# A change to a kernel

A Trainium2 kernel in raw Bass. Each change is traced through the code before it is run; then its result is given, and at the end why.

## The inputs

From the reference program:

~~~python
kernel_name = 'mk_sandwich_d2_jaxref_r8_1e5724'
~~~

The reference program's inputs, by name, type and shape:

~~~text
L0_attn_x: float32 [4, 1024, 256]
L0_attn_W: float32 [256, 768]
L0_attn_b: float32 [768]
L0_ffn_gate_W_packed: int32 [2048, 128]
L0_ffn_gate_scales: float32 [2048, 8]
L0_ffn_up_W_packed: int32 [2048, 128]
L0_ffn_up_scales: float32 [2048, 8]
L0_ffn_down_W_packed: int32 [256, 1024]
L0_ffn_down_scales: float32 [256, 64]
L1_attn_Wq: float32 [256, 256]
L1_attn_Wk: float32 [256, 256]
L1_attn_Wv: float32 [256, 256]
L1_attn_Wu: float32 [256, 256]
L1_attn_Wo: float32 [256, 256]
L1_ffn_gate_w: float32 [8, 256]
L1_ffn_gate_b: float32 [8]
L1_ffn_bias: float32 [8]
L1_ffn_w1: float32 [8, 176, 256]
L1_ffn_b1: float32 [8, 176]
L1_ffn_w2: float32 [8, 256, 176]
L1_ffn_b2: float32 [8, 256]
~~~

## The kernel

This version passes the check below. Parts that the changes do not touch are left out, as marked.

~~~python
from contextlib import ExitStack
import concourse.bass as bass
from concourse import mybir
ALU = mybir.AluOpType
ACT = mybir.ActivationFunctionType
AX_X = mybir.AxisListType.X
F32 = mybir.dt.float32
F32R = mybir.dt.float32r
I32 = mybir.dt.int32
U32 = mybir.dt.uint32
FP8 = mybir.dt.float8e4
P = 128
D = 256
KC = D // P
B = 4
TOK = 4 * 1024
NT = TOK // P
GT = 4
GW = GT * P
NG = NT // GT
ST = NT // B
MLP = 2048
FC = MLP // P
E, EH = 8, 176
MH = E * EH
MC = MH // P
HD = 16
# ... lines 28 to 30 left out
NEWTON = 3
HEAD_OPS = 3 + 3 * NEWTON
E_BASE = 2.718281828459045
FP8_UNIT = 64.0
FRONT0 = {"A": 0, "B": NG, "C": 2 * NG, "D": 3 * NG}
UPDATE0 = {"B": 0, "C": 2 * NG, "D": 3 * NG}
G0, U0, G1, U1, O0, O1, T0, T1 = range(8)
# ... lines 38 to 45 left out
def build_program(nc, x_in, wqkv, bqkv, packed, scales, wl1, wo, w1, b1, w2, b2, gate_w, gate_b, gate_bias,
                  ident_in, mask_in, sel_in, out):
    with ExitStack() as ctx:
        def place(name, shape, dt, at):
            at = (at + 31) // 32 * 32
            size = 4
            for n in shape[1:]:
                size *= n
            assert at + size <= nc.sbuf_usable_end, (name, at + size)
            return nc.alloc_sbuf_tensor_at(name, shape, dt, offset=at), at + size
        top = nc.sbuf_base
        x, top = place("x", [P, NT, D], F32, top)
# ... lines 58 to 62 left out
        xh, xl = (xh0, xh1), (xl0, xl1)
# ... lines 64 to 80 left out
        b1s, region_q = place("b1s", [P, MC], F32, top)
        qT, region_w = place("qT", [P, KC, TOK], F32, region_q)
        wch, at = place("wch", [P, KC, 4 * D], F32R, region_q)
        wcl, at = place("wcl", [P, KC, 4 * D], F32R, at)
        woh, at = place("woh", [P, KC, D], F32R, at)
        wol, at = place("wol", [P, KC, D], F32R, at)
        wcraw, at = place("wcraw", [P, KC, 5 * D], F32, region_w - KC * 5 * D * 4)
        assert at <= region_w
        sel, at = place("sel", [2 * E, MH], F32, region_q)
        selr, at = place("selr", [2 * E, MH], F32R, at)
        assert at <= region_q + 2 * KC * 4 * D * 4
        gw, at = place("gw", [P, KC, E], F32, region_w - KC * 5 * D * 4)
        gwh, at = place("gwh", [P, KC, E], F32R, at)
        gwl, at = place("gwl", [P, KC, E], F32R, at)
        gb, at = place("gb", [P, 2, E], F32, at)
        gbs, at = place("gbs", [P, E], F32, at)
        b2s, at = place("b2s", [2 * E, D], F32, at)
        b2h, at = place("b2h", [2 * E, D], F32R, at)
        b2l, at = place("b2l", [2 * E, D], F32R, at)
        score, at = place("score", [P, GT, E], F32, at)
        best, at = place("best", [P, GT, 8], F32, at)
        besti, at = place("besti", [P, GT, 8], U32, at)
        bestf, at = place("bestf", [P, GT, 8], F32, at)
        iota, at = place("iota", [P, E], F32, at)
        gap, at = place("gap", [P, GT], F32, at)
        ebase, at = place("ebase", [P, GT], F32, at)
        second, at = place("second", [P, GT], F32, at)
        denom, at = place("denom", [P, GT], F32, at)
        gate1, at = place("gate1", [P, GT], F32, at)
        gate2, at = place("gate2", [P, GT], F32, at)
        pick1, at = place("pick1", [P, GT, E], F32, at)
        pick2, at = place("pick2", [P, GT, E], F32, at)
        comb, at = place("comb", [P, GT, 2 * E], F32R, at)
        combT0, at = place("combT0", [2 * E, GW], F32R, at)
        combT1, at = place("combT1", [2 * E, GW], F32R, at)
        combT = (combT0, combT1)
        assert at <= region_w
        wah, at = place("wah", [P, KC, 3 * D], F32R, region_w)
        wal, region_f = place("wal", [P, KC, 3 * D], F32R, at)
        hid0, at = place("hid0", [P, GW], F32, region_w)
        hid1, at = place("hid1", [P, GW], F32, at)
        hh0, at = place("hh0", [P, GW], F32R, at)
        hh1, at = place("hh1", [P, GW], F32R, at)
        hl0, at = place("hl0", [P, GW], F32R, at)
        hl1, at = place("hl1", [P, GW], F32R, at)
        assert at <= region_f
        hid, hh, hl = (hid0, hid1), (hh0, hh1), (hl0, hl1)
        wfh, at = place("wfh", [P, DQ, 3, 2, P], F32R, region_f)
        wfl, region_s = place("wfl", [P, DQ, 3, 2, P], F32R, at)
        last_steps = 2 * 3 * 2 * P * 4
        rT_first, _ = place("rT_first", [P, KC, GW], F32, region_f + DQ * 3 * 2 * P * 4 - last_steps)
        ry_first, _ = place("ry_first", [P, GT, D], F32, region_s - last_steps)
        waraw, _ = place("waraw", [P, KC, 3 * D], F32, region_s - KC * 3 * D * 4)
        qh, at = place("qh", [P, KC, ST * P], F32R, region_f)
        ql, at = place("ql", [P, KC, ST * P], F32R, at)
        kvh0, at = place("kvh0", [P, 2 * D], F32R, at)
        kvh1, at = place("kvh1", [P, 2 * D], F32R, at)
        kvl0, at = place("kvl0", [P, 2 * D], F32R, at)
        kvl1, at = place("kvl1", [P, 2 * D], F32R, at)
        kvh, kvl = (kvh0, kvh1), (kvl0, kvl1)
        us, at = place("us", [P, NT, D], F32, at)
        obuf, at = place("obuf", [P, ST, D], F32, at)
        sq, at = place("sq", [P, GT, D], F32, at)
        oh, at = place("oh", [P, KC, GW], F32R, at)
        ol, at = place("ol", [P, KC, GW], F32R, at)
        state, at = place("state", [P, KC, P], F32, at)
        stateh, at = place("stateh", [P, KC, P], F32R, at)
        statel, at = place("statel", [P, KC, P], F32R, at)
        mask, at = place("mask", [P, P], F32, at)
        hsum, at = place("hsum", [P, ST * NH], F32, at)
        hrstd, at = place("hrstd", [P, ST * NH], F32, at)
        hwork, at = place("hwork", [P, ST * NH], F32, at)
        w1raw_at = region_s - KC * MH * 4
        assert at <= w1raw_at
        w1raw, _ = place("w1raw", [P, KC, MH], F32, w1raw_at)
        w2raw, _ = place("w2raw", [P, MC, D], F32, region_w)
        w1h, at = place("w1h", [P, KC, MH], F32R, region_f)
        w1l, at = place("w1l", [P, KC, MH], F32R, at)
        w2h, at = place("w2h", [P, MC, D], F32R, at)
        w2l, at = place("w2l", [P, MC, D], F32R, at)
        assert at <= w1raw_at
        pk0, at = place("pk0", [P, 3, P], I32, region_s)
        pk1, at = place("pk1", [P, 3, P], I32, at)
        sc0, at = place("sc0", [P, 3, P], F32, at)
        sc1, at = place("sc1", [P, 3, P], F32, at)
        pk, sc = (pk0, pk1), (sc0, sc1)
        code, at = place("code", [P, 3, P], I32, at)
        field, at = place("field", [P, 3, P], I32, at)
        ksb, at = place("ksb", [P, GW], F32, at)
        weight, at = place("weight", [P, 3, 2, P], F32, at)
        rT, at = place("rT", [P, KC, GW], F32, region_s)
        ry, at = place("ry", [P, GT, D], F32, at)
        ps = ctx.enter_context(nc.psum_tensor("ps", [P, 8, GW], F32))
        def token_major(bank):
            return ps[:, bank:bank + 2, :].rearrange("p b (t c) -> p (b t) c", t=2)
        tok_banks = token_major(T0)
        names = ("w1_hi w1_lo w2_hi w2_lo sel_hi rt_hi rt_lo sel_raw u_neg "
# ... lines 178 to 180 left out
                 "u_turned u_stats u_mv u_var u_rstd u_nm u_normed u_added u_scaled "
# ... lines 182 to 191 left out
        S = {n: ctx.enter_context(nc.semaphore(n)) for n in names}
# ... lines 193 to 220 left out
        def _(sp):
# ... lines 222 to 254 left out
            sp.dma_start(mask[:], mask_in).then_inc(S["consts"], 16)
# ... lines 256 to 258 left out
            sp.dma_start(gw[:], gate_w).then_inc(S["wd_raw"], 16)
            sp.dma_start(gb[:, 0, :], gate_b.unsqueeze(0).to_broadcast([P, E])).then_inc(S["wd_raw"], 16)
            sp.dma_start(gb[:, 1, :], gate_bias.unsqueeze(0).to_broadcast([P, E])).then_inc(S["wd_raw"], 16)
            sp.dma_start(b2s[0:E, :], b2).then_inc(S["wd_raw"], 16)
            sp.dma_start(b2s[E:2 * E, :], b2).then_inc(S["wd_raw"], 16)
            sp.wait_ge(S["c_q"], NG * KC)
            sp.dma_start(sel[:], sel_in).then_inc(S["sel_raw"], 16)
            def store(b):
                for half in range(2):
                    g = b * 2 + half
                    sp.wait_ge(S["u_added"], g + (UPDATE0["D"] + 1))
# ... lines 270 to 274 left out
        def _(pe):
            def product(dst, terms, start=True, stop=True, group_check=True):
                n = len(terms)
                for k, (ah, al, bh, bl) in enumerate(terms):
                    pe.matmul(dst, ah, bl, start=start and k == 0, stop=False, skip_group_check=not group_check)
                    pe.matmul(dst, ah, bh, start=False, stop=False, skip_group_check=not group_check)
                    last = pe.matmul(dst, al, bh, start=False, stop=stop and k == n - 1,
                                     skip_group_check=not group_check)
                return last
            def front(F, updates):
                if not (isinstance(updates, int) and updates == 0):
                    pe.wait_ge(S["u_normed"], updates)
                if not (isinstance(F, int) and F == 0):
                    pe.wait_ge(S["f_lo"], F * 2)
                pe.wait_ge(S["f_xn"], F + 1)
                for k in range(KC):
                    for t in range(GT):
                        last = pe.transpose(ps[:, T0 + k, t * P:(t + 1) * P], xn[:, t, k * P:(k + 1) * P], ident[:])
                last.then_inc(S["f_turned"], 1)
            def update_turn(updates, fronts, src=rT):
# ... lines 295 to 300 left out
                last.then_inc(S["u_turned"], 1)
# ... lines 302 to 370 left out
            def mlp_down(half, c, slot):
                for m in range(KC):
                    step = c // 2 * 2 + m
                    last = product(ps[:, O0 + m, :], [(wfh[:, step, 2, c % 2, :], wfl[:, step, 2, c % 2, :],
                                                       hh[slot][:], hl[slot][:])], start=c == 0, stop=c == FC - 1)
                return last
            def mlp_slot(g, half, c, left, prev):
                if c == 3 and prev is None:
                    pe.wait_ge(S["dq_lo"], CREDIT + DQ)
                if c == 1 and prev is not None:
                    result_turn("B", prev)
                if c == 5 and left > 0:
                    attention_turn(g + 1)
                if c == 10:
                    front(g + (FRONT0["B"] + 1), g * 2 + 2 if left > 0 else 2 * NG - 1)
            front_ready(FRONT0["B"])
            pe.wait_ge(S["dq_lo"], CREDIT + DQ - 2)
            run_groups(pe, LEAD["B"], FC, *hidden_layer("B", FC, mlp_pre, mlp_down, mlp_slot))
            def kv_u(g, half, t):
                tk = slice(t * P, (t + 1) * P)
                product(ps[:, 2 + t % 2, :], [(xh[half][:, k, tk], xl[half][:, k, tk], wch[:, k, D:3 * D],
# ... lines 392 to 394 left out
                elif not (isinstance(g, int) and g == 0):
                    pe.wait_ge(S["c_qlo"], g * KC + (t + 1 - KC))
                product(ps[:, t % 2, 0:D], [(xh[half][:, k, tk], xl[half][:, k, tk], wch[:, k, 3 * D:4 * D],
                                             wcl[:, k, 3 * D:4 * D]) for k in range(KC)]).then_inc(S["c_u"], 1)
            def q_projection(g, half):
                for m in range(KC):
                    pe.wait_ge(S["c_ucopied"], g * GT + (m + 3))
                    cols = slice(m * P, (m + 1) * P)
                    product(ps[:, m, :], [(wch[:, k, cols], wcl[:, k, cols], xh[half][:, k, :], xl[half][:, k, :])
                                          for k in range(KC)]).then_inc(S["c_q"], 1)
            def accumulate(b, g, half, t):
                pe.wait_ge(S["c_kvlo"], g * GT + (t + 1))
                first, final = half == 0 and t == 0, half == 1 and t == GT - 1
                if first and not (isinstance(b, int) and b == 0):
                    pe.wait_ge(S["c_masked"], b)
                for m in range(KC):
                    kc, vc = slice(m * P, (m + 1) * P), slice(D + m * P, D + (m + 1) * P)
                    last = product(ps[:, O0, m * P:(m + 1) * P],
                                   [(kvh[t % 2][:, kc], kvl[t % 2][:, kc], kvh[t % 2][:, vc], kvl[t % 2][:, vc])],
# ... lines 414 to 427 stand in the diff
            def output_turn(h, half, bank=T0):
                pe.wait_ge(S["c_gated"], h + 1)
                for k in range(KC):
                    for t in range(GT):
                        last = pe.transpose(ps[:, bank + k, t * P:(t + 1) * P],
                                            obuf[:, half * GT + t, k * P:(k + 1) * P], ident[:])
                last.then_inc(S["o_turned"], 1)
            def output_product(h, bank=T0):
                pe.wait_ge(S["o_hi"], h * 2 + 2)
                pe.wait_ge(S["o_lo"], CREDIT + h * 2 + 2)
                for t in range(GT):
                    tk = slice(t * P, (t + 1) * P)
                    last = product(token_major(bank)[:, t, :], [(oh[:, k, tk], ol[:, k, tk], woh[:, k, :], wol[:, k, :])
                                                                for k in range(KC)])
                last.then_inc(S["u_turned"], 1)
            def step(b, g, half, seq=None, h=None):
                first = isinstance(g, int) and g == 0
                front_ready(g + FRONT0["C"])
                kv_u(g, half, 0)
                if first:
# ... lines 448 to 450 left out
                if seq is not None:
                    attend(seq, 0)
                if not first:
                    front(g + (FRONT0["C"] + 1), g + (UPDATE0["C"] - 3) if h is not None else UPDATE0["C"])
                kv_u(g, half, 2)
                accumulate(b, g, half, 1)
                if seq is not None:
                    attend(seq, 1)
                if h is not None:
                    pe.wait_ge(S["f_lo"], g * 2 + (FRONT0["C"] * 2 + 4))
                    output_turn(h, 1 - half)
                kv_u(g, half, 3)
                if first:
                    front(FRONT0["C"] + 1, UPDATE0["C"])
                accumulate(b, g, half, 2)
                if seq is not None:
                    attend(seq, 2)
                if h is not None:
                    output_product(h)
                if seq is not None:
                    attend(seq, 3)
# ... lines 472 to 480 left out
                step(b + 1, b * 2 + 2, 0, seq=b, h=b * 2 - 1)
            sequences(pe, 1, B - 2, phase_c)
            step(B - 1, NG - 1, 1, h=NG - 4)
            def router(F, half, bank=T0):
                front_ready(F)
                for t in range(GT):
                    tk = slice(t * P, (t + 1) * P)
                    last = product(ps[:, bank, t * E:(t + 1) * E], [(xh[half][:, k, tk], xl[half][:, k, tk],
                                                                     gwh[:, k, :], gwl[:, k, :]) for k in range(KC)])
                last.then_inc(S["r_scores"], 1)
            def router_turn(g, bank=T1):
                pe.wait_ge(S["r_comb"], g + 1)
# ... lines 493 to 515 stand in the diff
                cols = slice(c * P, (c + 1) * P)
                product(ps[:, bank, :], [(w1h[:, k, cols], w1l[:, k, cols], xh[half][:, k, :], xl[half][:, k, :])
                                         for k in range(KC)]).then_inc(S["pre_ready"], 1)
                pe.matmul(ps[:, bank + 1, :], selr[:, cols], combT[half][:], start=True, stop=True) \
                    .then_inc(S["up_ready"], 1)
            def expert_down(half, c, slot):
                for m in range(KC):
                    cols = slice(m * P, (m + 1) * P)
                    if c == 0:
                        pe.matmul(ps[:, O0 + m, :], b2l[:, cols], combT[half][:], start=True, stop=False)
                        pe.matmul(ps[:, O0 + m, :], b2h[:, cols], combT[half][:], start=False, stop=False)
                    last = product(ps[:, O0 + m, :], [(w2h[:, c, cols], w2l[:, c, cols], hh[slot][:], hl[slot][:])],
                                   start=False, stop=c == MC - 1)
                return last
            def expert_slot(g, half, c, left, prev):
                if c == 0 and left > 0 and prev is not None:
                    front(g + (FRONT0["D"] + 1), g + (UPDATE0["D"] - 1))
                if c == 2 and left > 0:
                    if prev is None:
                        pe.wait_ge(S["u_normed"], UPDATE0["D"])
# ... lines 536 to 538 left out
                if c == 5 and prev is not None:
                    if left > 0:
                        pe.wait_ge(S["r_copied"], g + 2)
                    result_turn("D", prev, left == 0)
            pe.wait_ge(S["u_normed"], UPDATE0["D"] - 1)
            pe.wait_ge(S["sel_hi"], 1)
            pe.wait_ge(S["w2_lo"], MC)
            pe.wait_ge(S["r_copied"], 1)
            run_groups(pe, LEAD["D"], MC, *hidden_layer("D", MC, expert_pre, expert_down, expert_slot))
            result_turn("D", NG - 1, True)
        @block.scalar
        def _(act):
            def front(F, half):
                act.wait_ge(S["f_turned"], F + 1)
                for k in range(KC):
                    act.activation(xh[half][:, k, :], ps[:, T0 + k, :], ACT.Copy).then_inc(S["f_hi"], 1)
            def update(n, bank=T0, dst=ry):
                act.wait_ge(S["u_rstd"], n + 1)
                act.wait_ge(S["u_nm"], n + 1)
                act.wait_ge(S["u_added"], n)
                for t in range(GT):
                    last = act.activation(dst[:, t, :], token_major(bank)[:, t, :], ACT.Identity,
                                          bias=unm[:, t:t + 1], scale=urstd[:, t:t + 1])
                last.then_inc(S["u_normed"], 1)
# ... lines 563 to 566 left out
            act.activation(wah[:], waraw[:], ACT.Copy).then_inc(S["wa_hi"], 1)
# ... lines 568 to 601 left out
            def copy_acc(g, phase, n):
                scale = FP8_UNIT * FP8_UNIT if phase == "B" else 1.0
                act.wait_ge(S["down_done"], g * FC + FC if phase == "B" else g * MC + (NG * FC + MC))
                act.wait_ge(S["u_turned"], n)
                for m in range(KC):
                    act.activation(rT[:, m, :], ps[:, O0 + m, :], ACT.Copy, scale=scale).then_inc(S["acc_copied"], 1)
            def hidden_layer(phase, chunks, func, bias, scale, slot_work):
                n0 = 0 if phase == "B" else NG * FC
                def chunk(g, half, c, left):
# ... lines 611 to 617 left out
                    act.activation(hh[par][:], hid[par][:], ACT.Copy).then_inc(S["hid_hi"], 1)
                return (lambda: None), chunk, slot_work
            def mlp_slot(g, half, c, left, prev):
                if c == 0 and prev is not None:
                    copy_acc(prev, "B", prev * 2 + 2)
                if c == 4 and prev is not None:
                    update(prev * 2 + 2)
                if c == 8 and left > 0:
                    update(in_attention_update(g + 1))
                if c == 12:
                    front(g + (FRONT0["B"] + 1), 1 - half)
                if c == 14 and left == 0:
                    act.wait_ge(S["wc_raw"], 32)
                    act.activation(wch[:], wcraw[:, :, 0:4 * D], ACT.Copy).then_inc(S["wc_hi"], 1)
                    act.activation(woh[:], wcraw[:, :, 4 * D:5 * D], ACT.Copy).then_inc(S["wc_hi"], 1)
            act.preload_act_table(ACT.Gelu_apprx_tanh)
            run_groups(act, LEAD["B"], FC, *hidden_layer("B", FC, ACT.Gelu_apprx_tanh, lambda c: 0.0, FP8_UNIT, mlp_slot))
            copy_acc(NG - 1, "B", 2 * NG - 1)
            act.preload_act_table(ACT.Silu)
            def kv_u(g, t):
                act.wait_ge(S["c_kv"], g * GT + (t + 1))
                act.activation(kvh[t % 2][:, 0:D], ps[:, 2 + t % 2, 0:D], ACT.Relu)
                act.activation(kvh[t % 2][:, D:2 * D], ps[:, 2 + t % 2, D:2 * D], ACT.Copy).then_inc(S["c_kvhi"], 1)
# ... lines 641 to 644 left out
                for m in range(KC):
                    act.wait_ge(S["c_q"], g * KC + (m + 1))
                    act.activation(qh[:, m, half * GW:(half + 1) * GW], ps[:, m, :], ACT.Relu).then_inc(S["c_qhi"], 1)
            def output_hi(h, bank=T0):
# ... lines 649 to 657 stand in the diff
                elif not (isinstance(b, int) and b == 0):
                    act.wait_ge(S["c_hsum"], b * 2)
                act.activation(sq[:, pair % 2 * 2:pair % 2 * 2 + 2, :], o, ACT.Square).then_inc(S["c_ocopied"], 1)
            def step(g, half, seq=None, h=None):
                first = isinstance(g, int) and g == 0
                kv_u(g, 0)
                kv_u(g, 1)
                if seq is not None:
                    attend(seq, 0)
                if first:
                    update(2 * NG - 1)
                else:
                    front(g + (FRONT0["C"] + 1), 1 - half)
                kv_u(g, 2)
                if seq is not None:
                    attend(seq, 1)
                if h is not None:
                    output_hi(h)
                kv_u(g, 3)
                if first:
                    front(FRONT0["C"] + 1, 1)
                if seq is not None:
                    attend(seq, 2)
                    attend(seq, 3)
                q_hi(g, half)
                if h is not None:
                    update(h + UPDATE0["C"])
# ... lines 685 to 692 left out
            def gates(g, half, bank=T1):
                act.wait_ge(S["r_turned"], g + 1)
                act.activation(combT[half][:], ps[0:2 * E, bank, :], ACT.Copy).then_inc(S["r_copied"], 1)
            def expert_slot(g, half, c, left, prev):
                if c == 0 and prev is not None:
                    copy_acc(prev, "D", prev + UPDATE0["D"])
                if c == 2 and left > 0 and prev is not None:
                    front(g + (FRONT0["D"] + 1), 1 - half)
                if c == 6 and left > 0:
                    gates(g + 1, 1 - half)
                if c == 8 and prev is not None:
                    update(prev + UPDATE0["D"])
                if prev is None and isinstance(g, int) and g == 0:
                    split_next(c)
            def w1_hi(c):
                cols = slice(c * P, (c + 1) * P)
                act.activation(w1h[:, :, cols], w1raw[:, :, cols], ACT.Copy).then_inc(S["w1_hi"], 1)
            def w2_hi(c):
                act.activation(w2h[:, c, :], w2raw[:, c, :], ACT.Copy).then_inc(S["w2_hi"], 1)
# ... lines 712 to 739 stand in the diff
        @block.vector
        def _(dve):
            dve.memset(neghalf[:], -0.5).then_inc(S["half_ready"], 1)
            dve.sem_inc(S["v_done"], CREDIT)
# ... lines 744 to 755 left out
            def front_norm(F, g, between=lambda t: None):
                dve.wait_ge(S["f_rstd"], F + 1)
                dve.wait_ge(S["f_turned"], F)
                for t in range(GT):
                    last = dve.tensor_scalar(xn[:, t, :], x[:, bass.ds(g * GT + t, 1), :].rearrange("p o c -> p (o c)"),
                                             fmv[:, t, 0:1], frstd[:, t:t + 1], ALU.subtract, ALU.mult)
                    between(t)
                last.then_inc(S["f_xn"], 1)
            def front_lo(F, half):
                for k in range(KC):
                    dve.wait_ge(S["f_hi"], F * 2 + (k + 1))
                    dve.tensor_tensor(xl[half][:, k, :], ps[:, T0 + k, :], xh[half][:, k, :].bitcast(F32),
                                      ALU.subtract).then_inc(S["f_lo"], 1)
            def update_stats(n, bank=T0):
                dve.wait_ge(S["u_turned"], n + 1)
                apart(dve)
                for t in range(GT):
                    last = dve.bn_stats(ustats[:, t, :], token_major(bank)[:, t, :])
                last.then_inc(S["u_stats"], 1)
                dve.wait_ge(S["u_stats"], n + 1)
                if not (isinstance(n, int) and n == 0):
                    dve.wait_ge(S["u_nm"], n)
                apart(dve)
                for t in range(GT):
                    last = dve.bn_aggr(umv[:, t, :], ustats[:, t, :])
                last.then_inc(S["u_mv"], 1)
            def scale(g, n, dst=rT):
                dve.wait_ge(S["u_turned"], n)
# ... lines 784 to 787 left out
            def column_totals(b0, b1):
# ... lines 789 to 792 left out
                dve.tensor_tensor(coltot[:, b0:b1], sums[:, :, 0, :], sums[:, :, 1, :], ALU.add).then_inc(S["col_tot"], 1)
# ... lines 794 to 808 left out
            dve.tensor_tensor(wal[:], waraw[:], wah[:].bitcast(F32), ALU.subtract).then_inc(S["wa_lo"], 1)
# ... lines 810 to 877 left out
            def mlp_slot(g, half, c, left, prev):
# ... lines 879 to 899 left out
                if c == 14 and left == 0:
                    front_norm(FRONT0["C"] + 1, 1)
                if c == 15 and left == 0:
                    dve.wait_ge(S["wc_hi"], 2)
                    dve.tensor_tensor(wcl[:], wcraw[:, :, 0:4 * D], wch[:].bitcast(F32), ALU.subtract) \
                        .then_inc(S["wc_lo"], 1)
                    dve.tensor_tensor(wol[:], wcraw[:, :, 4 * D:5 * D], woh[:].bitcast(F32), ALU.subtract) \
                        .then_inc(S["wc_lo"], 1)
            run_groups(dve, LEAD["B"], FC, *hidden_layer("B", FC, mlp_slot))
            def kv_lo(g, t):
                dve.wait_ge(S["c_kvhi"], g * GT + (t + 1))
                dve.scalar_tensor_tensor(kvl[t % 2][:, 0:D], ps[:, 2 + t % 2, 0:D], 0.0,
                                         kvh[t % 2][:, 0:D].bitcast(F32), ALU.max, ALU.subtract)
                dve.tensor_tensor(kvl[t % 2][:, D:2 * D], ps[:, 2 + t % 2, D:2 * D],
                                  kvh[t % 2][:, D:2 * D].bitcast(F32), ALU.subtract).then_inc(S["c_kvlo"], 1)
            def q_lo(g, half):
                for m in range(KC):
                    dve.wait_ge(S["c_qhi"], g * KC + (m + 1))
                    dve.scalar_tensor_tensor(ql[:, m, half * GW:(half + 1) * GW], ps[:, m, :], 0.0,
                                             qh[:, m, half * GW:(half + 1) * GW].bitcast(F32), ALU.max, ALU.subtract) \
                        .then_inc(S["c_qlo"], 1)
            def gate(h, half):
                if half == 0:
                    dve.wait_ge(S["c_hrstd"], h * (HEAD_OPS // 2) + HEAD_OPS)
                heads = obuf[:, half * GT:(half + 1) * GT, :].rearrange("p t (h d) -> p (t h) d", d=HD)
                rstd = hrstd[:, half * GT * NH:(half + 1) * GT * NH].unsqueeze(2).to_broadcast([P, GT * NH, HD])
                dve.tensor_tensor(heads, heads, rstd, ALU.mult).then_inc(S["c_scaled"], 1)
            def output_lo(h, bank=T0):
                for k in range(KC):
                    dve.wait_ge(S["o_hi"], h * 2 + (k + 1))
                    dve.tensor_tensor(ol[:, k, :], ps[:, bank + k, :], oh[:, k, :].bitcast(F32), ALU.subtract) \
                        .then_inc(S["o_lo"], 1)
            def mask_state(b):
                dve.wait_ge(S["c_state"], b + 1)
                for m in range(KC):
                    last = dve.scalar_tensor_tensor(state[:, m, :], ps[:, O0, m * P:(m + 1) * P], 1.0 / HD, mask[:],
                                                    ALU.mult, ALU.mult)
                last.then_inc(S["c_masked"], 1)
                dve.wait_ge(S["c_masked"], b + 1)
                dve.tensor_copy(stateh[:], state[:]).then_inc(S["c_sthi"], 1)
                dve.wait_ge(S["c_sthi"], b + 1)
                dve.tensor_tensor(statel[:], state[:], stateh[:].bitcast(F32), ALU.subtract).then_inc(S["c_stlo"], 1)
            def head_sums(b, half):
                dve.wait_ge(S["c_ocopied"], b * (ST // 2) + (half * 2 + 2))
                dve.tensor_reduce(hsum[:, half * GT * NH:(half + 1) * GT * NH],
                                  sq[:].rearrange("p t (h d) -> p (t h) d", d=HD),
                                  AX_X, ALU.add).then_inc(S["c_hsum"], 1)
            def head_rstd(b, ops):
                guess = hrstd[:].bitcast(I32)
                for k in ops:
                    if k == 0:
                        dve.wait_ge(S["c_hsum"], b * 2 + 2)
                        ins = dve.tensor_scalar(hsum[:], hsum[:], 1.0 / HD, 1e-24, ALU.mult, ALU.max)
                    else:
                        dve.wait_ge(S["c_hrstd"], b * HEAD_OPS + k)
                        if k == 1:
                            ins = dve.tensor_scalar(guess, hsum[:].bitcast(I32), 1, None, ALU.logical_shift_right)
                        elif k == 2:
                            ins = dve.tensor_scalar(guess, guess, -1.0, float(0x5F3759DF), ALU.mult, ALU.add)
                        elif k % 3 == 0:
                            ins = dve.tensor_tensor(hwork[:], hrstd[:], hrstd[:], ALU.mult)
                        elif k % 3 == 1:
                            ins = dve.scalar_tensor_tensor(hwork[:], hwork[:], -0.5, hsum[:], ALU.mult, ALU.mult)
                        else:
                            ins = dve.scalar_tensor_tensor(hrstd[:], hwork[:], 1.5, hrstd[:], ALU.add, ALU.mult)
                    ins.then_inc(S["c_hrstd"], 1)
            def step(b, g, half, seq=None, h=None):
                first = isinstance(g, int) and g == 0
                F = g + (FRONT0["C"] + 1)
                gx = 0 if isinstance(g, int) and g == NG - 1 else g + 1
                if not first:
                    front_stats(F, gx, UPDATE0["C"] + 1 if isinstance(g, int) and g == NG - 1 else UPDATE0["C"])
                rstd = seq is not None and half == 1
# ... lines 973 to 989 left out
                if h is not None:
                    output_lo(h)
                kv_lo(g, 3)
                if first:
                    front_lo(F, 1)
                if seq is not None and half == 0:
                    head_sums(seq, 0)
                if h is not None:
                    update_stats(h + UPDATE0["C"])
# ... lines 999 to 1001 left out
                if seq is not None and half == 0:
                    head_sums(seq, 1)
# ... lines 1004 to 1014 left out
                def link(ins):
                    k[0] += 1
                    ins.then_inc(S["r_chain"], 1)
                    dve.wait_ge(S["r_chain"], g * RC + k[0])
                return link
            def pick(g, bank=T0):
                link = linker(g, [0])
                dve.wait_ge(S["r_scores"], g + 1)
                dve.tensor_tensor(score[:], ps[:, bank, 0:GT * E].rearrange("p (t e) -> p t e", e=E),
                                  gbs[:].unsqueeze(1).to_broadcast([P, GT, E]), ALU.add).then_inc(S["r_scored"], 1)
                dve.wait_ge(S["r_scored"], g + 1)
                apart(dve)
                for t in range(GT):
                    last = dve.max(best[:, t, :], score[:, t, :])
                last.then_inc(S["r_best"], 1)
                dve.wait_ge(S["r_best"], g + 1)
                apart(dve)
                for t in range(GT):
                    last = dve.max_index(besti[:, t, :], best[:, t, :], score[:, t, :])
                last.then_inc(S["r_found"], 1)
                dve.tensor_tensor(gap[:], best[:, :, 1], best[:, :, 0], ALU.subtract).then_inc(S["r_gap"], 1)
                dve.wait_ge(S["r_found"], g + 1)
                link(dve.tensor_copy(bestf[:], besti[:]))
                rows = iota[:].unsqueeze(1).to_broadcast([P, GT, E])
                link(dve.tensor_tensor(pick1[:], rows, bestf[:, :, 0:1].to_broadcast([P, GT, E]), ALU.is_equal))
                link(dve.tensor_tensor(pick2[:], rows, bestf[:, :, 1:2].to_broadcast([P, GT, E]), ALU.is_equal))
            def combine(g):
                k = [3]
                link = linker(g, k)
                dve.wait_ge(S["r_second"], g + 1)
                link(dve.tensor_scalar(denom[:], second[:], 1.0, None, ALU.add))
                link(dve.reciprocal(gate1[:], denom[:]))
                link(dve.tensor_tensor(gate2[:], gate1[:], second[:], ALU.mult))
                link(dve.tensor_tensor(pick1[:], pick1[:], gate1[:].unsqueeze(2).to_broadcast([P, GT, E]), ALU.mult))
                link(dve.tensor_tensor(pick2[:], pick2[:], gate2[:].unsqueeze(2).to_broadcast([P, GT, E]), ALU.mult))
                link(dve.tensor_tensor(pick1[:], pick1[:], pick2[:], ALU.add))
                assert k[0] == RC
                dve.tensor_copy(comb[:, :, 0:E], pick1[:]).then_inc(S["r_comb_hi"], 1)
                dve.wait_ge(S["r_comb_hi"], g + 1)
                dve.tensor_tensor(comb[:, :, E:2 * E], pick1[:], comb[:, :, 0:E].bitcast(F32), ALU.subtract) \
                    .then_inc(S["r_comb"], 1)
            def w1_lo(c):
                dve.wait_ge(S["w1_hi"], c + 1)
                cols = slice(c * P, (c + 1) * P)
                dve.tensor_tensor(w1l[:, :, cols], w1raw[:, :, cols], w1h[:, :, cols].bitcast(F32), ALU.subtract) \
                    .then_inc(S["w1_lo"], 1)
            def w2_lo(c):
                dve.wait_ge(S["w2_hi"], c + 1)
                dve.tensor_tensor(w2l[:, c, :], w2raw[:, c, :], w2h[:, c, :].bitcast(F32), ALU.subtract) \
                    .then_inc(S["w2_lo"], 1)
            dve.wait_ge(S["rt_hi"], 2)
            for lo, raw, hi in ((gwl, gw, gwh), (b2l, b2s, b2h)):
# ... lines 1067 to 1078 stand in the diff
            front_lo(FRONT0["D"] + 1, 1)
            dve.wait_ge(S["r_bias"], 1)
# ... lines 1081 to 1094 stand in the diff
                if c == 4 and left > 0:
                    pick(g + 1)
                if c == 5 and left > 0:
                    combine(g + 1)
                if c == 7 and prev is not None:
                    update_stats(prev + UPDATE0["D"])
                if c == 9 and left > 1:
                    front_stats(g + (FRONT0["D"] + 2), g + 2, g + (UPDATE0["C"] + 3))
                if c == 10 and left > 1:
# ... lines 1104 to 1109 stand in the diff
        def _(pool):
            pool.sem_inc(S["dq_w"], CREDIT)
            pool.sem_inc(S["dq_lo"], CREDIT)
            pool.wait_ge(S["half_ready"], 1)
            def front(F):
                pool.wait_ge(S["f_mv"], F + 1)
                pool.wait_ge(S["f_xn"], F)
                apart(pool)
                pool.tensor_scalar(fvar[:], fmv[:, :, 1], EPS, None, ALU.add).then_inc(S["f_var"], 1)
                pool.wait_ge(S["f_var"], F + 1)
                pool.tensor_tensor(frstd[:], fvar[:], neghalf[:, 0:GT], ALU.pow).then_inc(S["f_rstd"], 1)
            def update_rstd(n):
                pool.wait_ge(S["u_mv"], n + 1)
                apart(pool)
                pool.tensor_scalar(uvar[:], umv[:, :, 1], EPS, None, ALU.add).then_inc(S["u_var"], 1)
                pool.tensor_scalar(unm[:], umv[:, :, 0], -1.0, None, ALU.mult).then_inc(S["u_neg"], 1)
# ... lines 1126 to 1129 left out
                pool.tensor_tensor(unm[:], unm[:], urstd[:], ALU.mult).then_inc(S["u_nm"], 1)
            def update_add(n, g, result=ry):
# ... lines 1132 to 1134 left out
                pool.tensor_tensor(xg, xg, result[:], ALU.add).then_inc(S["u_added"], 1)
            def update(n, g):
                update_rstd(n)
                update_add(n, g)
# ... lines 1139 to 1145 left out
            def phase_a(b, last_b=False):
                for half in range(2):
# ... lines 1148 to 1158 left out
                    def dequant_lo(s):
                        step = g * 2 + s
                        pool.wait_ge(S["dq_hi"], step + 1)
                        pool.tensor_tensor(wfl[:, bass.ds(step, 1)].rearrange("p o m n c -> p (o m n c)"),
                                           weight[:].rearrange("p m n c -> p (m n c)"),
                                           wfh[:, bass.ds(step, 1)].bitcast(F32).rearrange("p o m n c -> p (o m n c)"),
                                           ALU.subtract).then_inc(S["dq_lo"], 1)
# ... lines 1166 to 1196 left out
            def gate(h, half):
# ... lines 1198 to 1200 left out
                pool.tensor_tensor(o, o, us[:, bass.ds(h * GT, GT), :], ALU.mult).then_inc(S["c_gated"], 1)
# ... lines 1202 to 1282 left out
~~~

## The check

Each version is built for the chip and then run in the instruction-level simulator with its race detector on. The run must end, and the outputs must be finite and agree with the reference within bounds. A version can fail by a data race, a semaphore race, a deadlock, NaN or inf, wrong values, a read of memory that it has not written, or a refusal by the build. The simulator fills memory that was never written with NaN and refuses most reads of bytes that still belong to an earlier tile. The race detector takes semaphore waits and drains, with what follows from them, as order. Queue order serves between TensorE's matmuls and transposes, except in the row-tile case below; on another engine it does not order a compute instruction's write after an earlier compute instruction's read, whatever the distance. It also counts as data races, when nothing orders them, two engines on one PSUM bank and 32-partition quadrant, reads included; two matmuls from different row tiles of one tiling mode into one bank and quadrant; and two Pool instructions in which different Q7 cores both read or both write the same 16 partitions, the cores being counted from each operand's start partition. A wait on an engine's compute instruction covers its earlier compute instructions. Most reads of SBUF or PSUM bytes last written under another tensor's name are refused, padding included.

## Change 1, to the kernel above

~~~diff
--- before.py
+++ after.py
@@ -414,14 +414,16 @@
                                    start=first and m == 0, stop=final and m == KC - 1, group_check=False)
                 if final:
                     last.then_inc(S["c_state"], 1)
-            def attend(b, pair):
+            def attend(b, pair, bank=O1):
                 pe.wait_ge(S["c_stlo"], b + 1)
-                if not (isinstance(b, int) and b == 0 and pair == 0):
+                if isinstance(b, int) and b == B - 1:
+                    pe.wait_ge(S["c_ocopied"], b * (ST // 2) + max(pair - 1, 0))
+                elif not (isinstance(b, int) and b == 0 and pair == 0):
                     pe.wait_ge(S["c_ocopied"], b * (ST // 2) + pair)
                 for t in (pair * 2, pair * 2 + 1):
                     for m in range(KC):
                         tk = slice(t * P, (t + 1) * P)
-                        last = product(ps[:, O1, t % 2 * D + m * P:t % 2 * D + (m + 1) * P],
+                        last = product(ps[:, bank, t % 2 * D + m * P:t % 2 * D + (m + 1) * P],
                                        [(qh[:, m, tk], ql[:, m, tk], stateh[:, m, :], statel[:, m, :])],
                                        group_check=False)
                 last.then_inc(S["c_o"], 1)
@@ -493,23 +495,21 @@
                 for t in range(GT):
                     last = pe.transpose(ps[0:2 * E, bank, t * P:(t + 1) * P], comb[:, t, :].bitcast(F32), ident[:])
                 last.then_inc(S["r_turned"], 1)
-            attend(B - 1, 0)
-            attend(B - 1, 1)
             pe.wait_ge(S["c_ucopied"], NG * GT)
             pe.wait_ge(S["c_qlo"], NG * KC)
+            for pair in range(ST // 2):
+                attend(B - 1, pair, O1 - pair % 2)
             output_turn(NG - 3, 1, G0)
-            attend(B - 1, 2)
             pe.wait_ge(S["rt_hi"], 2)
             pe.wait_ge(S["rt_lo"], 2)
+            pe.wait_ge(S["c_ocopied"], NT // 2)
             router(FRONT0["D"], 0, O0)
-            attend(B - 1, 3)
             output_product(NG - 3, G0)
             front(FRONT0["D"] + 1, UPDATE0["D"] - 3)
             output_turn(NG - 2, 0, G1)
-            output_product(NG - 2, G1)
             pe.wait_ge(S["f_lo"], FRONT0["D"] * 2 + 4)
             output_turn(NG - 1, 1)
-            pe.wait_ge(S["c_ocopied"], NT // 2)
+            output_product(NG - 2, G1)
             router_turn(0, O1)
             output_product(NG - 1)
             def expert_pre(half, c, bank):
@@ -649,9 +649,9 @@
                 act.wait_ge(S["o_turned"], h + 1)
                 for k in range(KC):
                     act.activation(oh[:, k, :], ps[:, bank + k, :], ACT.Copy).then_inc(S["o_hi"], 1)
-            def attend(b, pair):
+            def attend(b, pair, bank=O1):
                 act.wait_ge(S["c_o"], b * (ST // 2) + (pair + 1))
-                o = ps[:, O1, :].rearrange("p (t c) -> p t c", t=2)
+                o = ps[:, bank, :].rearrange("p (t c) -> p t c", t=2)
                 act.activation(obuf[:, pair * 2:pair * 2 + 2, :], o, ACT.Copy)
                 if pair >= 2:
                     act.wait_ge(S["c_hsum"], b * 2 + 1)
@@ -712,28 +712,28 @@
             def split_next(c):
                 if c + 3 < MC:
                     w1_hi(c + 3)
+                if c == 1:
+                    update(NG - 1 + UPDATE0["C"])
             act.wait_ge(S["wd_raw"], 112)
             for hi, raw in ((gwh, gw), (b2h, b2s)):
                 act.activation(hi[:], raw[:], ACT.Copy).then_inc(S["rt_hi"], 1)
-            attend(B - 1, 0)
-            attend(B - 1, 1)
+            for pair in range(ST // 2):
+                attend(B - 1, pair, O1 - pair % 2)
             output_hi(NG - 3, G0)
-            attend(B - 1, 2)
-            attend(B - 1, 3)
-            front(FRONT0["D"] + 1, 1)
             for c in range(3):
                 w1_hi(c)
+            act.wait_ge(S["c_gated"], NG - 2)
+            front(FRONT0["D"] + 1, 1)
+            for c in range(MC):
+                w2_hi(c)
+            output_hi(NG - 2, G1)
             update(NG - 3 + UPDATE0["C"], G0)
             act.wait_ge(S["sel_raw"], 16)
             act.activation(selr[:], sel[:], ACT.Copy).then_inc(S["sel_hi"], 1)
-            act.wait_ge(S["c_gated"], NG - 2)
-            for c in range(MC):
-                w2_hi(c)
-            output_hi(NG - 2, G1)
-            update(NG - 2 + UPDATE0["C"], G1)
+            act.wait_ge(S["u_turned"], UPDATE0["D"] - 1)
             output_hi(NG - 1)
             gates(0, 0, O1)
-            update(NG - 1 + UPDATE0["C"])
+            update(NG - 2 + UPDATE0["C"], G1)
             run_groups(act, LEAD["D"], MC, *hidden_layer("D", MC, ACT.Silu, lambda c: b1s[:, c:c + 1], 1.0, expert_slot))
             copy_acc(NG - 1, "D", NG - 1 + UPDATE0["D"])
             update(NG - 1 + UPDATE0["D"])
@@ -1067,12 +1067,13 @@
                 dve.tensor_tensor(lo[:], raw[:], hi[:].bitcast(F32), ALU.subtract).then_inc(S["rt_lo"], 1)
             dve.tensor_tensor(gbs[:], gb[:, 0, :], gb[:, 1, :], ALU.add).then_inc(S["r_bias"], 1)
             gate(NG - 3, 1)
+            head_sums(B - 1, 0)
             front_stats(FRONT0["D"] + 1, 1, UPDATE0["C"] + 2)
-            head_sums(B - 1, 0)
+            head_sums(B - 1, 1)
             output_lo(NG - 3, G0)
-            front_norm(FRONT0["D"] + 1, 1)
-            head_sums(B - 1, 1)
-            head_rstd(B - 1, range(HEAD_OPS))
+            head_rstd(B - 1, range(0, 3))
+            front_norm(FRONT0["D"] + 1, 1, between=lambda t: head_rstd(B - 1, range(3 + t, 4 + t)))
+            head_rstd(B - 1, range(3 + GT, HEAD_OPS))
             gate(NG - 2, 0)
             gate(NG - 1, 1)
             update_stats(NG - 3 + UPDATE0["C"], G0)
@@ -1081,14 +1082,15 @@
             dve.wait_ge(S["r_consts"], E + 1)
             pick(0, O0)
             output_lo(NG - 2, G1)
-            combine(0)
             for c in range(3):
                 w1_lo(c)
+            combine(0)
+            for c in range(5):
+                w2_lo(c)
             update_stats(NG - 2 + UPDATE0["C"], G1)
-            for c in range(MC):
+            output_lo(NG - 1)
+            for c in range(5, MC):
                 w2_lo(c)
-            output_lo(NG - 1)
-            update_stats(NG - 1 + UPDATE0["C"])
             def expert_slot(g, half, c, left, prev):
                 if c == 2 and left > 0 and prev is not None:
                     front_lo(g + (FRONT0["D"] + 1), 1 - half)
@@ -1104,6 +1106,8 @@
                     front_norm(g + (FRONT0["D"] + 2), g + 2)
                 if prev is None and isinstance(g, int) and g == 0 and c + 3 < MC:
                     w1_lo(c + 3)
+                if prev is None and isinstance(g, int) and g == 0 and c == 0:
+                    update_stats(NG - 1 + UPDATE0["C"])
             run_groups(dve, LEAD["D"], MC, *hidden_layer("D", MC, expert_slot))
             update_stats(NG - 1 + UPDATE0["D"])
         @block.gpsimd
~~~

### Trace

1. Hunks, in order.
- PE `attend` takes `bank=O1`. For b = B-1 the `c_ocopied` threshold becomes `b*4 + max(pair-1, 0)`.
- PE tail: four `attend(B - 1, pair, O1 - pair % 2)` now come before `output_turn(NG - 3, 1, G0)`. `c_ocopied` >= NT//2 moves before `router`, and `output_product(NG-2, G1)` moves after `output_turn(NG-1, 1)`.
- ACT `attend` takes `bank`; it touches `obuf`, `sq`, `c_o`, `c_ocopied` and `c_hsum`.
- ACT tail: all four attends come before `output_hi(NG-3, G0)`. `front`, `w1_hi`, `w2_hi` and the updates are reordered, a `u_turned` wait is added, and `update(NG-1+UPDATE0["C"])` moves into `split_next` at c == 1.
- DVE tail: `head_sums`, `head_rstd`, `front_norm`, `combine`, `w2_lo` and `output_lo` are reordered.
- DVE `expert_slot`: `update_stats(NG-1+UPDATE0["C"])` runs at chunk 0.

2. Constants: B = 4, NT = 32, NG = 8, ST = 8, GT = 4. Banks are G0=0, U0=1, G1=2, U1=3, O0=4, O1=5, T0=6, T1=7. The last sequence is b = 3, with pairs 0 to 3 in banks 5, 4, 5, 4.

3. Does the PSUM rotation hold? PE thresholds are 12, 12, 13, 14 for pairs 0 to 3.
- Pair 0 in bank 5 needs all of sequence 2 copied, count 12: met.
- Pair 1 in bank 4 takes the state accumulator's bank. Its reader is `mask_state`, and `pe.wait_ge(S["c_stlo"], b + 1)` with 4 follows the waits on `c_masked` and `c_sthi`, so that read is done.
- Pair 2 reuses bank 5 after 13, which is pair 0's Square. That increment also covers the Copy before it.
- Pair 3 reuses bank 4 after 14, which is pair 1's Square.
- `router(FRONT0["D"], 0, O0)` now writes bank 4 after `c_ocopied` >= 16, so pair 3 is read out.

The banks close.

4. Does `sq` hold? Pairs 0 and 1 wait `c_hsum` >= 6 before the Square. Pairs 2 and 3 wait `c_hsum` >= 7, the increment of `head_sums(3, 0)`, which itself waits `c_ocopied` >= 14. DVE runs it after `gate(NG - 3, 1)` and before `front_stats`, so no cycle is seen here. `sq` closes.

5. Does `obuf` hold? It is one buffer of ST = 8 tiles. ACT writes `obuf[:, pair*2:pair*2+2, :]`: pair 2 writes tiles 4:6 and pair 3 writes tiles 6:8. Which older data sits there?
- The loop calls `step(b + 1, b * 2 + 2, 0, seq=b, h=b * 2 - 1)`. For b = 2 it attends sequence 2 and outputs h = 3.
- `step(B - 1, NG - 1, 1, h=NG - 4)` outputs h = 4, half 0 of sequence 2.
- h = 5 = NG-3, half 1 of sequence 2, is therefore still in tiles 4:8 when the tail starts.
- Its remaining users are DVE `gate(NG - 3, 1)`, which scales `obuf[:, 4:8, :]` in place; Pool's gate, `pool.tensor_tensor(o, o, us[...], ALU.mult)`, which raises `c_gated` to 6 (the line defining `o` is left out); and PE `output_turn(NG - 3, 1, G0)`, which transposes `obuf[:, half * GT + t, ...]`, tiles 4 to 7.

6. What kept pair 2's write behind these before the change? ACT ran `output_hi(NG - 3, G0)` between pairs 1 and 2. That call waits `o_turned` >= 6, the completion of `output_turn(NG-3)`, which itself waited on `c_gated` >= 6. The step body has the same shape: `attend 0`, `attend 1`, `output_hi(h)`, `attend 2`. The change puts `output_hi` after pair 3, so that `o_turned` wait now comes after both writes.

7. Is there another path of order? ACT's pair 2 Copy comes right after `act.wait_ge(S["c_o"], 15)`.
- PE's pair 2 waits `c_stlo` >= 4 and `c_ocopied` >= 13. Before it stand `c_ucopied` >= 32 and `c_qlo` >= 16. None is raised by the tail's DVE gate, by Pool's gate of h = 5 or by `output_turn(5)`.
- PE queue order places `output_turn(5)` after the attends, so pair 2's `c_o` cannot imply that turn.
- The `c_hsum` >= 7 wait for pair 2 stands after the Copy into `obuf`, so it does not guard that Copy, not even against the DVE gate. For pair 3 it does cover `gate(NG-3, 1)`, but not Pool's multiply or the transposes.

In the other direction, `output_turn(5)` waits only `c_gated` >= 6. PE's last `c_ocopied` wait before it is 14, which is pair 1, so ACT's Copies of pairs 2 and 3 are not ordered before it either. The `c_ocopied` >= 16 wait comes after that turn.

So ACT writes `obuf` tiles 4:8 while DVE, Pool and PE use the same bytes, with nothing between them. This is a data race on SBUF. The values would be at risk too: h = 5 may get sequence 3's heads, and sequence 3's heads may be scaled by the old `hrstd`.

8. Could a hang come first? PE's four attends need ACT's Squares. ACT's pair 2 Square needs `head_sums(3, 0)`, which needs pairs 0 and 1 and DVE's `gate(5, 1)`; for half 1 that gate waits on nothing in its printed body. Then `output_turn(5)` needs `c_gated` 6 from Pool, whose waits are partly left out. No cycle shows.

9. Later tail.
- DVE `combine(0)` follows `w1_lo(0..2)`, whose `w1_hi` ACT issues earlier.
- ACT waits `u_turned` >= UPDATE0["D"]-1 = 23. That is `output_product(NG-2, G1)`, which needs `o_hi` 14 and `o_lo` 14 above CREDIT, both raised beforehand. The wait also keeps `output_hi(7)` from overwriting `oh` early.
- PE's `output_turn(7, 1)` before that product needs `c_gated` 8 and `f_lo` 52. ACT's `front` and DVE's `front_lo` for that front precede `output_hi(6)` and `output_lo(6)`.
- PE's expert start needs `u_normed` 23, which ACT's `update(22)` gives before its groups. `u_normed` 24 is asked at chunk 2 and supplied by `split_next(1)` after DVE's chunk-0 `update_stats`.

No cycle appears in the printed lines.

10. `head_rstd` in three ranges still covers 0 to 11: 0..2, then 3 to 6 through `between`, then 7 to 11. Operation 0 waits on `c_hsum` >= 8, and each later one waits on `c_hrstd`. `gate(NG-2, 0)` follows them. This closes.

11. Weighing: the bank rotation is sound, but the moved attends lose the `o_turned` wait that protected `obuf` tiles 4:8. The missing order exists on every schedule and is met early in the tail, before any output comparison. The forecast is a data race, with wrong values as the consequence behind it.

Verdict before the run: it fails with a data race (chance of passing: 3 in 100).

### Result

The version failed with a data race.

~~~text
RaceCondition: Single-core race (core 0)
WRITE(obuf_125) without proper synchronization with prior op WRITE(obuf_125) which is Pool instruction #225, but this WRITE is only synchronized with Pool instructions through #223.
Prior Instruction I-8983 :  PL TensorTensor out=[dt.float32@obuf_125_set+1024:[[2048, 128], [1, 1024]]] in=[dt.float32@obuf_125_set+1024:[[2048, 128], [1, 1024]], dt.float32@us_124_set+5120:[[8192, 128], [1, 1024]]] op=AluOpType.mult  update:S[c_gated]++1
Current Instruction I-5479 : ACT Activation wait:S[c_o]>=15 out=[dt.float32@obuf_125_set+1024:[[2048, 128], [1, 512]]] in=[dt.float32@ps_set+2560:[[4096, 128], [1, 512]], 0, 1, 0] func=ActivationFunctionType.Copy 
~~~

## Trying a fix

Steps 5 to 7 found this: I-5479 is ACT's pair 2 Copy, waiting `c_o` >= 15, and I-8983 (Pool #225) is the multiply of h = 5 on `obuf` tiles 4:8. The Copy has to wait for `o_turned` >= 6 again, without moving `output_hi`.

~~~diff
--- before.py
+++ after.py
@@ -719,4 +719,6 @@
                 act.activation(hi[:], raw[:], ACT.Copy).then_inc(S["rt_hi"], 1)
             for pair in range(ST // 2):
+                if pair == 2:
+                    act.wait_ge(S["o_turned"], NG - 2)
                 attend(B - 1, pair, O1 - pair % 2)
             output_hi(NG - 3, G0)
~~~

`o_turned` >= 6 follows the transposes of tiles 4:8, hence `c_gated` >= 6 and likely the DVE gate before it. Pairs 2 and 3 both stand behind it. The risk is a cycle, but PE's pairs 2 and 3 need only `c_ocopied` 13 and 14, which pairs 0 and 1 give, so `output_turn(NG - 3, 1, G0)` is reached. Left-out Pool lines and the reordered later tail may still hide a fault; a pass is likely. Chance of passing: 86 in 100.

The patched version passed the check.

The passing run confirms that this race is gone and that the added wait hangs nothing; the patched version was not run on a chip, and no hunk was tested alone. It cures the fault. It gives up ACT's Copies of pairs 2 and 3 ahead of the turn of h = 5. "need only `c_ocopied` 13 and 14" leaves out `c_stlo` >= 4, `c_ucopied` >= 32 and `c_qlo` >= 16. The DVE gate's place behind `c_gated` rests on left-out Pool lines, as its "likely" says.

## Why change 1 failed

The rule comes from the check: a write needs an order, made by semaphore waits or drains and what follows from them, behind another engine's earlier write or read of the same bytes. Before the change, the `o_turned` wait inside `output_hi(NG - 3, G0)` gave ACT's later Copies that path.

Pairs 0 and 1 lose nothing, for they already stood ahead of that call. A chip would be at risk too: the Trainium skill's architecture page calls the engines independent processors and unsynced access to the same memory a real hazard, so h = 5 could be corrupted (not run).

The trace in hindsight. Steps 5 to 7 decided it: they placed h = 5 in the reused tiles, named the lost wait and followed `c_o` 15 back to its sources. Step 7's "with nothing between them" is too wide: its own text orders pair 3's Copy after the DVE gate through `c_hsum` >= 7. The thresholds 12, 12, 13, 14 of step 3, `c_hsum` 6 and 7 of step 4, `u_turned` 23 and `f_lo` 52 of step 9 and the ranges of step 10 hold when recounted. The value damage and the pairs with the DVE gate and the PE transposes are likely, but the message names only the Pool pair. Step 8 left Pool's waits open because lines are left out; the result shows this race before any hang, and the patched version's pass shows that its own order does not hang.

To carry over. When a change moves writes into a reused buffer ahead of the call that waited on its last readers, trace the new writer's semaphore back to each earlier user of those tiles, not only the PSUM bank rotation.
